# A change to a kernel

A Trainium2 kernel in raw Bass. Each change is traced through the code before it is run; then its result is given, and at the end why.

## The inputs

The reference program's inputs, by name, type and shape:

~~~text
x: float32 [4, 1024, 256]
ctx_1024: float32 [4, 77, 256]
mask_BxSxS2_bk1: bool [4, 1024, 77]
L0_attn_W_kv_down: float32 [256, 128]
L0_attn_W_k_up: float32 [128, 256]
L0_attn_W_v_up: float32 [128, 256]
L0_attn_W_q: float32 [256, 256]
L0_attn_W_q_rope: float32 [256, 32]
L0_attn_W_k_rope: float32 [128, 32]
L0_attn_W_o: float32 [256, 256]
L0_xattn_q_w: float32 [256, 256]
L0_xattn_q_b: float32 [256]
L0_xattn_k_w: float32 [256, 256]
L0_xattn_k_b: float32 [256]
L0_xattn_v_w: float32 [256, 256]
L0_xattn_v_b: float32 [256]
L0_ffn_Wr: float32 [8, 256]
L0_ffn_w1: float32 [8, 256, 512]
L0_ffn_w3: float32 [8, 256, 512]
L0_ffn_w2: float32 [8, 512, 256]
~~~

## The kernel

This version passes the check below. Parts that the changes do not touch are left out, as marked.

~~~python
from contextlib import ExitStack
import numpy as np
import concourse.bass as bass
from concourse import mybir
F32 = mybir.dt.float32
F32R = mybir.dt.float32r
BF16 = mybir.dt.bfloat16
U32 = mybir.dt.uint32
U8 = mybir.dt.uint8
ALU = mybir.AluOpType
ACT = mybir.ActivationFunctionType
AX = mybir.AxisListType
P = 128
B, T, D = 4, 1024, 256
NT = T // P
NH, HD, DR, DC = 16, 16, 32, 128
NS, NSP = 77, 96
E = 8
HG = 4
NG = NH // HG
F = 512
NB = 2 * B * T // P + E
CAP = B * T + P
# ... lines 24 to 29 stand in the diff
MASKED = -1e9 / X_SCALE
CAUSAL = -1e30
WIDE = 256
HALF = T // 2
W_KV, W_Q, W_QR, W_KU, W_VU, W_KR, W_O = 0, 256, 768, 896, 1152, 1408, 1472
W_COLS = 1984
PROJ = ([("x", c, h) for h in range(2) for c in range(2)] + [("qr", 0, h) for h in range(2)]
        + [("ckv", 0, h) for h in range(2)] + [("kr", 0, h) for h in range(2)]
        + [("q", c, h) for c in range(2) for h in range(2)] + [("k", c, h) for c in range(2) for h in range(2)] + [("v", 0, j) for j in range(4)])
N_PROJ = len(PROJ)
N_SPLIT = 14
SPLIT = [sum(name in ("x", "ckv", "q", "k") for name, _, _ in PROJ[:u]) for u in range(N_PROJ)]
ROPE = [u for u in range(N_PROJ) if PROJ[u][0] in ("qr", "kr")]
QK = [u for u in range(N_PROJ) if PROJ[u][0] in ("q", "k")]
VALUES = [u for u in range(N_PROJ) if PROJ[u][0] == "v"]
LAST_PE = ((0, 1), (2, 3), (4,), (5,), (6,), (7,), (8, 9), (10,), (11, 12), (13, 14), (15, 16), (17,))
LAST_ACT = ((0, 1), (2, 3), (), (4,), (6,), (7, 5), (), (10,), (11, 12), (13, 14, 8), (15, 16, 9), (17,))
ROPE_STEPS = ((), ((0, 0),), ((0, 1), (1, 0)), ((1, 1),), ((2, 0),), ((3, 0),), ((2, 1),), ((3, 1),))
S1_UNITS = ([(i, (h, h + 1)) for i in range(NT // 2) for h in range(0, HG, 2)]
            + [(i, (h,)) for i in range(NT // 2, NT) for h in range(HG)])
SECOND = NT // 2 * HG // 2
N_S1 = len(S1_UNITS) + 1
S2_STEPS = [(j, c) for j in range(NT) for c in range(2) if c == 1 or j < NT // 2]
N_S2 = len(S2_STEPS) * HG
N_PV = len(S2_STEPS)
DIAG = [u for u, (j, c) in enumerate(S2_STEPS) if j * P >= c * HALF]
LAG = 1
S1_TIME = [int(t) for t in np.cumsum([0] + [len(hs) * (i + 1) * P + 64 for i, hs in S1_UNITS] + [P])]
S2_TIME = [int(t) for t in np.cumsum([0] + [(c + 1) * HALF - max(j * P, c * HALF) + 64 for j, c in S2_STEPS for _ in range(HG)])]
# ... lines 59 to 65 left out
        self.eng, self.sem, self.base, self.per, self.n = eng, sem, base, per, 0
# ... lines 67 to 70 left out
def layer(nc, x, ctxT, mask, w_all, kwT, qw, vwT, qb, kb, vb, wrT, w1, w3, w2, ident, causal, before,
          numbers, filling, rope, out):
    ctx = ExitStack()
    with ctx:
        top = [16512]
        def at(name, shape, dt, offset=None):
            size = int(np.prod(shape[1:])) * mybir.dt.size(dt)
            if offset is None:
                offset = top[0]
                top[0] += (size + 63) // 64 * 64
            return nc.alloc_sbuf_tensor_at(name, shape, dt, offset=offset)
# ... lines 82 to 84 left out
        def sem(name):
            return ctx.enter_context(nc.semaphore(name))
# ... lines 87 to 92 left out
        one = at("one", [P, P], F32)
        num = at("num", [P, NB], F32)
        kept = top[0]
        cs = at("cs", [2 * DR, T], F32)
        wh = at("wh", [P, W_COLS], F32R)
        wl = at("wl", [P, W_COLS], F32R)
        m_all = at("m_all", [P, 2, B, NSP], F32)
        brow = at("brow", [P, B, NSP], F32)
        vall = at("vall", [NSP, B, D], F32)
        wr = at("wr", [P, 2, NSP], F32)
        vaug = at("vaug", [P, NT, NH, HD + 1], F32)
        nmax = at("nmax", [P, HG * NT], F32)
        nmaxT = at("nmaxT", [HG * NT, P], F32R)
        xa_at = top[0]
        xa = at("xa", [P, NT, D], F32)
        stg = at("stg", [P, 2, 2, HALF], F32R, xa_at)
        ckh = at("ckh", [P, T], F32R)
        ckl = at("ckl", [P, T], F32R)
        r2 = region(16384)
        oT = at("oT", [P, NG, T], F32, r2)
        r1 = region(32768)
# ... lines 114 to 126 stand in the diff
        att = at("att", [P, NT, D], F32, r1 + 8192)
        sc = at("sc", [P, NT, NS], F32, kbs_at)
        keep = at("keep", [P, NT, NS], F32, kbs_at + 2496)
        neg = at("neg", [P, NT, NS], F32, kbs_at + 2 * 2496)
        pxT = at("pxT", [NSP, NT, P], F32, kbs_at + 3 * 2496 + 640)
        after_kbs = top[0]
        px = at("px", [P, NT, NSP], F32)
        x2 = at("x2", [P, NT, W_ROW], F32)
        x2b = at("x2b", [P, NT, W_ROW], F32, r1 - NT * W_ROW * 4 // 64 * 64 - 64)
        ids = at("ids", [P, NT], F32)
        mk = at("mk", [P, NT, NS], U8)
        picks = at("picks", [P, NT, 2], F32)
        bef = at("bef", [P, P], F32)
        oh = at("oh", [P, 3, NT, E], F32)
        run_ = at("run_", [P, NT, E], F32)
        pos = at("pos", [P, NT, E], F32)
        sel = at("sel", [P, 2, NT, E], F32)
        slf = at("slf", [P, 2, NT], F32)
# ... lines 145 to 155 left out
        top8 = at("top8", [P, NT, E], F32)
        idx8 = at("idx8", [P, NT, E], U32)
        sl = at("sl", [P, 4, NT], F32)
        set_at = qs_at + 16384
        w_in = at("w_in", [P, W_COLS], F32, r1)
        cst_f = at("cst_f", [P, 2, P], F32, set_at + 13376)
        cxT = at("cxT", [P, 2, B * NS], F32, set_at)
        kw_s = at("kw_s", [P, 2, D], F32, set_at + 2560)
        qw_s = at("qw_s", [P, 2, D], F32, set_at + 4608)
        vw_s = at("vw_s", [P, 2, D], F32, set_at + 6656)
        kxT = at("kxT", [P, 2, B * NS], F32, set_at + 8704)
        bias_s = at("bias_s", [P, 4], F32, set_at + 11264)
        qb_b = at("qb_b", [P, 2, P], F32, set_at + 11328)
        vb_b = at("vb_b", [P, D], F32, set_at + 12352)
        ps = ctx.enter_context(nc.psum_tensor("ps", [P, 8, 512], F32))
        scr_q = nc.dram_tensor("scr_q", [B, 2, D, T], F32)
        scr_k = nc.dram_tensor("scr_k", [B, 2, D, T], F32)
        sums = nc.dram_tensor("sums", [2 * B * T + 2 * E * P, D], F32)
# ... lines 174 to 179 stand in the diff
        with nc.Block() as block:
            @block.sync
            def _(sp):
                sp.dma_start(w_in[:, :], w_all).then_inc(s_w, 16)
                sp.dma_start(idf[:, :], ident).then_inc(s_c, 16)
                sp.dma_start(cst_f[:, :, :], causal).then_inc(s_c, 16)
                sp.dma_start(cs[:, :], rope).then_inc(s_c, 16)
                sp.dma_start(bef[:, :], before).then_inc(s_c, 16)
                sp.dma_start(num[:, :], numbers[:, 0:NB]).then_inc(s_c, 16)
                sp.dma_start(exp_at[:, :], numbers[:, NB:NB + E]).then_inc(s_c, 16)
                sp.dma_start(ids[:, :], numbers[:, NB + E:]).then_inc(s_c, 16)
                sp.wait_ge(s_init, 1)
                sp.dma_start(wr[:, :, 0:E], wrT.rearrange("(c p) e -> p c e", p=P)).then_inc(s_c, 16)
            @block.scalar
            def _(act):
                act.dma_start(cxT[:, :, :], ctxT.rearrange("(c p) n -> p c n", p=P)).then_inc(s_cx, 16)
                act.dma_start(kw_s[:, :, :], kwT.rearrange("(c p) n -> p c n", p=P)).then_inc(s_cx, 16)
                act.dma_start(qw_s[:, :, :], qw.rearrange("(c p) n -> p c n", p=P)).then_inc(s_cx, 16)
                act.dma_start(vw_s[:, :, :], vwT.rearrange("(c p) n -> p c n", p=P)).then_inc(s_cx, 16)
                act.dma_start(bias_s[:, 0:2], qb).then_inc(s_cx, 16)
                act.dma_start(bias_s[:, 2:4], kb).then_inc(s_cx, 16)
                act.dma_start(vb_b[:, :], vb.rearrange("(o n) -> o n", o=1).to_broadcast([P, D])).then_inc(s_cx, 16)
                act.wait_ge(s_w, 16)
                act.activation(wh[:, :], w_in[:, :], ACT.Copy).then_inc(s_wh, 1)
            @block.gpsimd
            def _(pool):
                pool.dma_start(xa[:, :, :], x[0].rearrange("(t p) d -> p t d", p=P)).then_inc(s_x, 16)
                pool.dma_start(xs[E * CAP:ROWS], filling[E * P:]).then_inc(s_sc, 16)
                pool.memset(wr[:, :, :], 0.0).then_inc(s_init, 1)
                pool.memset(m_all[:, :, :, :], 0.0).then_inc(s_init, 1)
                pool.memset(vall[:, :, :], 0.0).then_inc(s_init, 1)
                pool.memset(vaug[:, :, :, HD:HD + 1], 1.0).then_inc(s_init, 1)
                pool.memset(px[:, :, :], 0.0).then_inc(s_init, 1)
# ... lines 213 to 218 stand in the diff
                dve.wait_ge(s_c, 128)
                dve.tensor_copy(cst_b[:, 0, :], idf[:, :]).then_inc(s_wl, 1)
                dve.tensor_copy(cst_b[:, 1:3, :], cst_f[:, :, :]).then_inc(s_wl, 1)
                dve.wait_ge(s_wh, 1)
                dve.tensor_tensor(wl[:, :], w_in[:, :], wh[:, :].bitcast(F32), ALU.subtract).then_inc(s_wl, 1)
        s_pr, s_ph, s_pl = sem("proj_ready"), sem("proj_high"), sem("proj_low")
        s_rr, s_rs, s_vc = sem("rope_psum_read"), sem("rope_done"), sem("v_copied")
        s_stg = [sem(f"stage{i}_saved") for i in range(2)]
        s_qk = [[sem(f"heads_set{p}_half{h}") for h in range(2)] for p in range(2)]
        s_kb = [sem(f"klow_half{h}") for h in range(2)]
        s_s1, s_s1r = sem("scores_for_max"), sem("max_taken")
        s_mx = sem("max_rows_placed")
        s_s2, s_exp, s_pv = sem("scores_ready"), sem("probs_ready"), sem("probs_used")
        s_oT, s_tri, s_seen = sem("heads_out_copied"), sem("later_keys_zeroed"), sem("pool_saw_probs")
        s_xr, s_mk = sem("residual_loaded"), sem("mask_loaded")
        s_t1, s_t1r = sem("attn_turned"), sem("attn_normed")
        s_t2, s_t2h, s_t2l = sem("attnT_ready"), sem("attnT_high"), sem("attnT_low")
        s_t3, s_t3r = sem("y_ready"), sem("y_added")
# ... lines 237 to 241 left out
        s_t7, s_t7r = sem("xy_ready"), sem("xy_added")
        s_ve2, s_pow2, s_ln2 = sem("var2_ready"), sem("rstd2_ready"), sem("x2_ready")
# ... lines 244 to 250 left out
        s_ones = [sem(f"ones_row_set{p}") for p in range(2)]
# ... lines 252 to 260 left out
        def s2_bank(n):
            return (4, 5, 2, 3)[n % 4] if n >= (NG - 1) * N_S2 or n % N_S2 >= LATE else 4 + n % 2
# ... lines 263 to 265 left out
        assert r1 - kept >= 4 * 2 * E * 2 * F and kas_at == r1 + 32768 and qs_at == r1 + 65536
        w13h = at("w13h", [P, E, 2, 2, F], F32R, kept)
        w13l = at("w13l", [P, E, 2, 2, F], F32R, r1)
        w2s = at("w2s", [P, E, F // P, D], F32, qs_at)
        top[0] = kbs_at
# ... lines 271 to 313 left out
        def over(n, k):
            return n > k if isinstance(n, int) else True
        def last(n):
            return isinstance(n, int) and n == NB - 1
# ... lines 318 to 323 left out
            steps(NB - 1, DEEP - 1, NB // DEEP - 1)
        def row0(eng, n):
            return eng.value_load(first[0:1, n:n + 1] if isinstance(n, int) else first[0:1, bass.ds(n, 1)],
                                  min_val=0, max_val=ROWS - P)
        with nc.Block() as block:
            @block.gpsimd
            def _(pool):
                def hold(before_):
                    pool.wait_ge(s_held, before_ + 1)
                    pool.tensor_tensor(mark[:, 1:2], nhalf[:, 0:1], nhalf[:, 0:1], ALU.mult).then_inc(s_held, 1)
                pool.tensor_tensor(mark[:, 1:2], nhalf[:, 0:1], nhalf[:, 0:1], ALU.mult).then_inc(s_held, 1)
                def rope_add(b, m):
                    pool.wait_ge(s_rr, b * 4 + m + 1)
                    pool.sem_inc(s_seen, 1)
                    pool.tensor_tensor(rt[:, m % 2, 2, :], rt[:, m % 2, 0, :], rt[:, m % 2, 1, :], ALU.add).then_inc(s_ra, 1)
                def rope_low(b, m):
                    cols = slice(m % 2 * HALF, (m % 2 + 1) * HALF)
                    pool.wait_ge(s_rh, b * 4 + m + 1)
                    pool.sem_inc(s_seen, 1)
                    pool.tensor_tensor(rs[:, m // 2 * 2 + 1, cols], rt[:, m % 2, 2, :], rs[:, m // 2 * 2, cols].bitcast(F32),
                                       ALU.subtract).then_inc(s_rs, 1)
                for m in range(4):
                    rope_add(0, m)
                    rope_low(0, m)
# ... lines 348 to 353 stand in the diff
                    pool.wait_ge(s_exp, (b * NG + g) * N_S2 + (u + 1) * HG)
                    pool.sem_inc(s_seen, 1)
                    pool.affine_select(pT[:, u % 2, :, 0:P], pT[:, u % 2, :, 0:P], pattern=[[0, HG], [1, P]], compare_op=ALU.is_ge,
                                       fill=zero, base=0, channel_multiplier=-1).then_inc(s_tri, 1)
                def batch(b, then):
                    for g in range(NG):
                        for n in range(len(DIAG)):
                            zero_later_keys(b, g, n)
                            if then and g == NG - 1:
                                for m, low_ in ROPE_STEPS[n]:
                                    (rope_low if low_ else rope_add)(b + 1, m)
                        if g == 0:
                            pool.wait_ge(s_sc, b * 2 * NT * 16 + 16)
                            pool.tensor_tensor(mark[:, 0:1], nhalf[:, 0:1], nhalf[:, 0:1], ALU.mult).then_inc(s_left, 1)
                    def power(k, hf, ready, done_sem):
                        half = slice(hf * NT // 2, (hf + 1) * NT // 2)
                        pool.wait_ge(ready, b * 2 + hf + 1)
                        pool.tensor_tensor(rstd[:, k, half], ve[:, k, half], nhalf[:, half], ALU.pow).then_inc(done_sem, 1)
                    power(0, 0, s_ve1, s_pow1)
                    power(0, 1, s_ve1, s_pow1)
                    if then:
                        for s in s_stg:
                            pool.wait_ge(s, (b + 1) * 64 + 64)
                        pool.sem_inc(s_seen, 1)
                        pool.dma_start(xa[:, :, :], x[bass.ds((b + 2) % B, 1)].rearrange("o (t p) d -> p (o t) d", p=P)
                                       ).then_inc(s_x, 16)
                    power(1, 0, s_ve2, s_pow2)
                    power(1, 1, s_ve2, s_pow2)
                    pool.wait_ge(s_meta, b * 2 + 2)
                    pool.wait_ge(s_x2b, b + 1)
                    pool.wait_ge(s_slot, b * 2 + 2)
                    hold(b)
                    for t in range(NT):
                        for k, rows in enumerate((x2, x2b)):
                            pool.indirect_dma_start(
                                out=xs[:, :], out_offset=bass.IndirectOffsetOnAxis(slots[:, k, t:t + 1], 0),
                                in_=rows[:, t, :], in_offset=None).then_inc(s_sc, 16)
                with pool.Fori(0, B - 1) as b:
                    batch(b, True)
                batch(B - 1, False)
                def send(n, d, uses):
                    pool.wait_ge(s_yc, n + 1)
                    hold(B + n)
                    pool.indirect_dma_start(out=sums[:, :], out_offset=bass.IndirectOffsetOnAxis(ib[:, d, :], 0),
                                            in_=yb[:, d, :], in_offset=None).then_inc(s_ys[d], 16)
                over_blocks(pool, send)
                for q in range(NQ):
                    if q % 2 == 0:
                        pool.wait_ge(s_z[q + 1], 16)
# ... lines 403 to 407 left out
            def _(sp):
                def load_heads(b, g, h, scr, dst, parts):
                    p, cols = g % 2, slice(h * HALF, (h + 1) * HALF)
                    for r, part in enumerate(parts):
                        src = scr[bass.ds(b, 1), part, g * HG * HD:(g + 1) * HG * HD, cols]
                        sp.dma_start(dst[r * HD:(r + 1) * HD, p, :, cols].bitcast(F32),
                                     src.rearrange("o (h r) n -> r (o h) n", r=HD)).then_inc(s_qk[p][h], 16)
                def load_q(b, g, h):
                    load_heads(b, g, h, scr_q, qs, (0, 1))
                def load_k(b, g, h):
                    load_heads(b, g, h, scr_k, kas, (0, 0))
                def load_klow(b, g, h):
                    cols = slice(h * HALF, (h + 1) * HALF)
                    for r in range(2):
                        src = scr_k[bass.ds(b, 1), 1, g * HG * HD:(g + 1) * HG * HD, cols]
                        sp.dma_start(kbs[r * HD:(r + 1) * HD, :, cols].bitcast(F32),
                                     src.rearrange("o (h r) n -> r (o h) n", r=HD)).then_inc(s_kb[h], 16)
                def place_rope(dst, part, sem_):
                    for h in range(2):
                        cols = slice(h * HALF, (h + 1) * HALF)
                        for k in range(2):
                            src = rs[:, part + (k if part == 0 else 0), cols].bitcast(F32)
                            sp.dma_start(dst[DR + k * DR:2 * DR + k * DR, :, cols].bitcast(F32),
                                         src.rearrange("p (o n) -> p o n", o=1).to_broadcast([DR, HG, HALF])
                                         ).then_inc(sem_[h], 16)
                def save_part(b, m):
                    name, c, h = PROJ[QK[m]]
                    sp.wait_ge(s_pl, b * N_SPLIT + 7 + m)
                    sp.sem_inc(s_spw, 1)
                    dst = (scr_q if name == "q" else scr_k)[bass.ds(b, 1), :, c * P:(c + 1) * P, h * HALF:(h + 1) * HALF]
# ... lines 438 to 444 stand in the diff
                    place_rope(qs[:, 0], 0, s_qk[0])
                    for m in range(6):
                        save_part(b, m)
                    sp.wait_ge(s_rs, b * 4 + 4)
                    sp.wait_ge(s_pr, b * N_PROJ + QK[3] + 1)
                    place_rope(kas[:, 0], 2, s_qk[0])
                    place_ones(0)
                    for m in range(6, 8):
                        save_part(b, m)
                    for s in s_stg:
                        sp.wait_ge(s, b * 64 + 64)
                    sp.sem_inc(s_spw, 1)
                    for h in range(2):
# ... lines 458 to 463 stand in the diff
                        sp.wait_ge(s_s2, b * NG * N_S2)
                        sp.sem_inc(s_spw, 1)
                    place_rope(qs[:, 1], 0, s_qk[1])
                    place_rope(kas[:, 1], 2, s_qk[1])
                    place_ones(1)
                    for h in range(2):
                        load_q(b, 1, h)
                        load_k(b, 1, h)
                    if not first:
                        sp.wait_ge(s_t7, b * NT)
                        sp.sem_inc(s_spw, 1)
                    place_rope(kbs, 3, s_kb)
                    for h in range(2):
                        load_klow(b, 0, h)
# ... lines 478 to 484 stand in the diff
                                sp.wait_ge(s_s2, (b * NG + g - 1) * N_S2 + (8 * HG if h == 0 else N_S2))
                                load_klow(b, g, h)
                                if g + 1 < NG:
                                    load_q(b, g + 1, h)
                                    load_k(b, g + 1, h)
                            if g == NG - 1:
                                sp.wait_ge(s_sc, b * 2 * NT * 16 + 16)
                                sp.sem_inc(s_spw, 1)
                                sp.dma_start(x2[:, :, 0:D], x[bass.ds(b, 1)].rearrange("o (t p) d -> p (o t) d", p=P)).then_inc(s_xr, 16)
                                sp.dma_start(mk[:, :, :], mask[bass.ds(b, 1)].rearrange("o (t p) n -> p (o t) n", p=P)).then_inc(s_mk, 16)
                    if then:
                        first_groups(b + 1, False)
                first_groups(0, True)
                with sp.Fori(0, B - 1) as b:
                    batch(b, True)
                batch(B - 1, False)
                def load_wide(e):
                    for k, w in enumerate((w1, w3)):
                        sp.dma_start(w13l[:, e, k, :, :].bitcast(F32), w[e].rearrange("(c p) f -> p c f", p=P)
                                     ).then_inc(s_wst[2 * e + k], 16)
                sp.wait_ge(s_pv, B * NG * N_PV)
# ... lines 506 to 513 left out
                for e in range(E):
                    n_e = sp.value_load(cnti[0:1, 2, e:e + 1].bitcast(U32), min_val=0, max_val=B * T)
# ... lines 516 to 544 left out
            def _(pe):
                def products(outp, terms, last=True, first=True):
                    for n, (a, w) in enumerate(terms):
                        ins = pe.matmul(outp, a, w, start=first and n == 0, stop=last and n == len(terms) - 1)
                    return ins
                def parts(ah, al, bh, bl):
                    return [(ah, bh), (al, bh), (ah, bl)]
                def wsl(o, n):
                    return wh[:, o:o + n], wl[:, o:o + n]
                def s1_unit(b, g, n):
                    slot, before_ = s1_slot(g, n)
                    if before_ is not None:
                        pe.wait_ge(s_s1r, b * NG * N_S1 + before_ + 1)
                    if g >= 2 and n < 2 and slot == 2:
                        pe.wait_ge(s_exp, (b * NG + g - 1) * N_S2)
                    if n < N_S1 - 1:
                        i, hs = S1_UNITS[n]
                        for bank, h in enumerate(hs if len(hs) == 2 else hs * 2):
                            k0 = bank * HALF if len(hs) == 1 else 0
# ... lines 564 to 571 stand in the diff
                        ins.then_inc(s_s1, 1)
                    else:
                        pe.wait_ge(s_s1r, b * NG * N_S1 + s1_at(g, n))
                        pe.transpose(ps[0:HG * NT, slot, 0:P], nmax[:, :], idf[:, :]).then_inc(s_s1, 1)
                def s2_unit(b, g, u, h):
                    n = g * N_S2 + u * HG + h
                    j, c = S2_STEPS[u]
                    q0, q1 = max(j * P, c * HALF), (c + 1) * HALF
                    w0 = min(q0, q1 - WIDE)
                    o = ps[:, s2_bank(n), 0:q1 - w0]
                    if g < NG - 1 and u * HG + h == LATE:
                        pe.wait_ge(s_s1r, b * NG * N_S1 + s1_at(g + 2, 0))
                    had = [m for m in range(n) if s2_bank(m) == s2_bank(n)]
# ... lines 585 to 591 stand in the diff
                    q0, q1 = max(j * P, c * HALF), (c + 1) * HALF
                    if u == 0 and g > 0:
                        pe.wait_ge(s_oT, b * NG + g)
                    if u in DIAG:
                        pe.wait_ge(s_tri, (b * NG + g) * len(DIAG) + DIAG.index(u) + 1)
                    else:
                        pe.wait_ge(s_exp, (b * NG + g) * N_S2 + (u + 1) * HG)
                    last = S2_STEPS.index((3, 0)) if c == 0 else N_PV - 1
                    for h in range(HG):
                        ins = pe.matmul(ps[h * 32:h * 32 + HD + 1, 6 + c, q0 - c * HALF:HALF],
                                        vaug[:, j, g * HG + h, :], pT[:, u % 2, h, 0:q1 - q0],
                                        start=j == 0, stop=u == last, tile_position=(0, h * 32))
                    ins.then_inc(s_pv, 1)
                freed = {"v": (s_vc, 4), "qr": (s_rr, 4), "kr": (s_rr, 4)}
                def proj(b, u, first=False):
                    name, c, h = PROJ[u]
                    cols = slice(h * HALF, (h + 1) * HALF)
                    ring = 6 if first else 2
# ... lines 610 to 632 left out
                        pe.wait_ge(s_pl, b * N_SPLIT + 6)
                        ins = products(o, parts(*wsl(W_KU + c * P, P), ckh[:, cols], ckl[:, cols]))
                    elif name == "qr":
                        pe.wait_ge(s_pl, b * N_SPLIT + 2 * (h + 1))
                        terms = []
                        for m in range(2):
                            terms += parts(*wsl(W_QR + m * 2 * DR, 2 * DR), xTh[:, m, cols], xTl[:, m, cols])
                        ins = products(o[0:2 * DR, :], terms)
                    elif name == "kr":
                        pe.wait_ge(s_pl, b * N_SPLIT + 6)
                        ins = products(o[0:2 * DR, :], parts(*wsl(W_KR, 2 * DR), ckh[:, cols], ckl[:, cols]))
                    else:
                        for t in range(2):
                            tok = slice((2 * h + t) * P, (2 * h + t + 1) * P)
                            vh, vl = wsl(W_VU, D)
                            ins = products(o[:, t * D:(t + 1) * D], [(ckh[:, tok], vh), (ckl[:, tok], vh), (ckh[:, tok], vl)])
                    ins.then_inc(s_pr, 1)
                def heads_here(b, g, h):
                    pe.wait_ge(s_qk[g % 2][h], b * 192 + (128 if g < 2 else 192))
                def first_maxima(b, n):
                    if n == 0:
                        pe.wait_ge(s_vc, b * 4 + 4)
                        if not isinstance(b, int) or b > 0:
                            pe.wait_ge(s_t3r, b * NT)
                        heads_here(b, 0, 0)
                    if n == SECOND:
                        heads_here(b, 0, 1)
                    s1_unit(b, 0, n)
                def attention(b, then):
                    def klow_here(g, h):
                        pe.wait_ge(s_kb[h], b * 160 + 64 + 32 * g)
                    def due(unit, k):
                        all_k = N_S2 - SPARE
                        return k >= FIRST and S1_TIME[unit] / S1_TIME[-1] <= S2_TIME[k] / S2_TIME[all_k]
                    for g in range(NG):
                        done = 0
                        if g == 0:
                            heads_here(b, 1, 0)
                            for done in range(AHEAD):
                                s1_unit(b, 1, done)
                            done = AHEAD
                        pe.wait_ge(s_mx, (b * NG + g + 1) * 16)
                        if g < 2:
                            pe.wait_ge(s_ones[g], b * 16 + 16)
                        klow_here(g, 0)
                        for u in range(N_PV):
                            if u == 8:
                                klow_here(g, 1)
                            for h in range(HG):
                                s2_unit(b, g, u, h)
                                k = u * HG + h
                                while g + 1 < NG and done < N_S1 and due(done, k):
                                    if done == 0:
                                        heads_here(b, g + 1, 0)
                                    if done == SECOND:
                                        heads_here(b, g + 1, 1)
                                    s1_unit(b, g + 1, done)
                                    done += 1
                                assert k < LATE or g + 1 == NG or done == N_S1
                            if then and g == NG - 1:
# ... lines 693 to 698 left out
                        assert g + 1 == NG or done == N_S1
                def batch(b, then):
                    attention(b, then)
                    def fill(*units):
                        if then:
                            for n in units:
                                first_maxima(b + 1, n)
                    pe.wait_ge(s_oT, b * NG + NG)
                    for t in range(NT + 2):
                        if t < NT:
                            if then and t < 2:
# ... lines 710 to 712 left out
                            for g in range(NG):
# ... lines 714 to 723 left out
                        if then and t >= NT:
# ... lines 725 to 735 left out
                    def turn(src, ready, done_sem, copied, between_=()):
                        for t in range(NT):
# ... lines 738 to 743 left out
                            if then and t == 3:
# ... lines 745 to 763 left out
                    for t in range(NT):
# ... lines 765 to 767 left out
                        pe.matmul(ps[:, 2 + t % 2, 0:D], pxT[:, t, :],
                                  vall[:, bass.ds(b, 1), :].rearrange("p o n -> p (o n)"),
                                  start=True, stop=True).then_inc(s_t7, 1)
# ... lines 771 to 784 left out
                    pe.matmul(ps[:, 1, 0:NT * E], one[:, :], picked, start=True, stop=True).then_inc(s_cnt, 1)
                    fill(*range(BEFORE_COUNTS, N_S1))
                    pe.wait_ge(s_cr, b * 2 + 2)
                for u in range(N_PROJ):
# ... lines 789 to 794 left out
                    for m in range(2):
                        ins = pe.matmul(ps[:, c, 0:B * NS], kw_s[:, m, c * P:(c + 1) * P], cxT[:, m, :],
                                        start=m == 0, stop=m == 1)
                    ins.then_inc(s_xk, 1)
                for b in range(B):
                    for m in range(2):
                        ins = pe.matmul(ps[0:NS, 2 + b, 0:D], cxT[:, m, b * NS:(b + 1) * NS], vw_s[:, m, :],
                                        start=m == 0, stop=m == 1)
                    ins.then_inc(s_xk, 1)
                pe.wait_ge(s_xk_read, 2)
                for c in range(2):
                    for q in range(2):
                        ins = pe.matmul(ps[:, c, 0:B * NS], qw_s[:, q, c * P:(c + 1) * P], kxT[:, q, :],
                                        start=q == 0, stop=q == 1)
                    ins.then_inc(s_xm, 1)
                pe.wait_ge(s_qbb, 2)
                pe.wait_ge(s_xm_read, 1)
                for q in range(2):
# ... lines 813 to 820 stand in the diff
                pe.wait_ge(s_own, 1)
                def turn_rows(n, d, uses):
                    p = d % 2
                    pe.wait_ge(s_xb[d], (uses + 1) * 16)
                    for c in range(2):
                        ins = pe.transpose(ps[:, p, c * P:(c + 1) * P], xb[:, d, c * P:(c + 1) * P], idf[:, :])
                    ins.then_inc(s_xt, 1)
                def expert(n):
                    return pe.value_load(owner[0:1, n:n + 1] if isinstance(n, int) else owner[0:1, bass.ds(n, 1)],
                                         min_val=0, max_val=E - 1)
                def wide(w, e, *at_):
                    return w[(slice(None), bass.ds(e, 1)) + at_ + (slice(None),)].rearrange("p o f -> p (o f)")
                def y_block(n, p, e):
                    pe.wait_ge(s_hc, n + 1)
                    if over(n, 0):
                        pe.wait_ge(s_yc, n)
                    else:
                        pe.wait_ge(s_w2, E * 16)
# ... lines 839 to 841 left out
                def block_steps(n, d, uses):
# ... lines 843 to 848 left out
                    for bank, part, done in ((2, 0, s_h1), (4, 1, s_h3)):
                        terms = [(a, w, c) for c in range(2) for a, w in ((xbh, w13h), (xbl, w13h), (xbh, w13l))]
                        for k, (a, w, c) in enumerate(terms):
                            ins = pe.matmul(ps[:, bank + p, :], a[:, p, c, :], wide(w, e, part, c), start=k == 0, stop=k == len(terms) - 1)
# ... lines 853 to 865 left out
            def _(act):
                def proj(b, u, first=False):
                    name, c, h = PROJ[u]
                    cols = slice(h * HALF, (h + 1) * HALF)
                    def high(dst):
                        act.wait_ge(s_pr, b * N_PROJ + u + 1)
# ... lines 872 to 876 left out
                    elif name in "qk":
                        m = QK.index(u)
# ... lines 879 to 885 left out
                    elif name == "v":
                        act.wait_ge(s_pr, b * N_PROJ + u + 1)
                        act.activation(vaug[:, 2 * h:2 * h + 2, :, 0:HD],
                                       proj_bank(u, first).rearrange("p (t h d) -> p t h d", t=2, h=NH), ACT.Copy).then_inc(s_vc, 1)
                def batch(b, then):
                    for g in range(NG):
                        for u, (j, c) in enumerate(S2_STEPS):
                            q0, q1 = max(j * P, c * HALF), (c + 1) * HALF
                            w0 = min(q0, q1 - WIDE)
                            if g * N_PV + u >= 2:
                                act.wait_ge(s_pv, b * NG * N_PV + g * N_PV + u - 1)
                            for h in range(HG):
                                n = g * N_S2 + u * HG + h
                                act.wait_ge(s_s2, b * NG * N_S2 + n + 1)
                                act.activation(pT[:, u % 2, h, 0:q1 - q0], ps[:, s2_bank(n), q0 - w0:q1 - w0], ACT.Exp,
                                               scale=ATT_SCALE).then_inc(s_exp, 1)
                            if then and g == NG - 1:
                                for m in LAST_ACT[u]:
                                    proj(b + 1, m)
                        act.wait_ge(s_pv, (b * NG + g + 1) * N_PV)
# ... lines 906 to 914 left out
                    if then:
                        proj(b + 1, VALUES[0])
                        proj(b + 1, VALUES[1])
                    def copies(ready, dst, done_sem, between_=()):
                        for t in range(NT):
# ... lines 920 to 922 left out
                            if then and t == 3:
# ... lines 924 to 937 left out
                for u in range(N_PROJ):
# ... lines 939 to 974 left out
                for q in range(NQ):
                    act.dma_start(z2[:, q, :, :], sums[B * T + q * QT * P:B * T + (q + 1) * QT * P].rearrange(
# ... lines 977 to 983 left out
            def _(dve):
                def proj(b, u, first=False):
# ... lines 986 to 995 left out
                    elif name in "qk":
                        m = QK.index(u)
                        low(stg[:, m % 2, 1, :], stg[:, m % 2, 0, :])
                    elif name in ("qr", "kr"):
                        m = ROPE.index(u)
                        dve.wait_ge(s_pr, b * N_PROJ + u + 1)
                        if m >= 2:
                            dve.wait_ge(s_rs, b * 4 + m - 1)
# ... lines 1004 to 1006 left out
                def maxima(b, g, n):
                    slot, _ = s1_slot(g, n)
                    dve.wait_ge(s_s1, b * NG * N_S1 + s1_at(g, n) + 1)
                    if n < N_S1 - 1:
                        i, hs = S1_UNITS[n]
                        k = hs[0] * NT + i
                        if len(hs) == 2:
                            dve.tensor_reduce(nmax[:, k:k + NT + 1:NT], ps[:, slot:slot + 2, 0:(i + 1) * P],
                                              AX.X, ALU.max, negate=True).then_inc(s_s1r, 1)
                        else:
                            dve.tensor_reduce(nmax[:, k:k + 1],
                                              ps[:, slot:slot + 2, :].rearrange("p s n -> p (s n)")[:, 0:(i + 1) * P],
                                              AX.X, ALU.max, negate=True).then_inc(s_s1r, 1)
                    else:
                        if g > 0:
                            dve.wait_ge(s_mx, (b * NG + g) * 16)
                        dve.tensor_copy(nmaxT[:, :], ps[0:HG * NT, slot, 0:P]).then_inc(s_s1r, 1)
                def batch(b, then):
                    step = Steps(dve, s_dve, b, DVE_STEPS)
                    m = 0
                    def maxima_to(end):
                        nonlocal m
                        while then and m < end:
                            maxima(b + 1, 0, m)
                            m += 1
                    for g in range(1, NG):
                        for n in range(N_S1):
                            maxima(b, g, n)
                    if then:
# ... lines 1036 to 1039 left out
                    dve.wait_ge(s_s2, (b + 1) * NG * N_S2)
# ... lines 1041 to 1109 left out
                    for t in range(NT):
                        dve.wait_ge(s_t7, b * NT + t + 1)
# ... lines 1112 to 1117 left out
                        if t == NT // 2 + 2:
                            norm(1, 0, x2, s_pow2, s_ln2)
                    variance(1, 1, s_ve2)
                    maxima_to(7)
                    norm(1, 1, x2, s_pow2, s_ln2)
# ... lines 1123 to 1168 left out
                    for k, rows in enumerate((x2, x2b)):
                        dve.tensor_tensor(rows[:, :, D:D + 1], top8[:, :, k:k + 1], g_of, ALU.mult)
                        dve.tensor_scalar(rows[:, :, D + 1], ids[:, :], float(k * B * T), None, ALU.add).then_inc(s_meta, 1)
# ... lines 1172 to 1178 left out
                    step(dve.tensor_scalar(ids[:, :], ids[:, :], float(T), None, ALU.add))
# ... lines 1180 to 1182 left out
                    for e in range(E):
                        ins = dve.tensor_tensor_scan(run_[:, :, e], one[:, 0:NT], tot[:, :, e], taken[:, e:e + 1], ALU.mult, ALU.add)
# ... lines 1185 to 1202 left out
                for u in range(N_PROJ):
# ... lines 1204 to 1207 left out
                dve.wait_ge(s_init, 8)
# ... lines 1209 to 1212 left out
                for b in range(B):
                    dve.wait_ge(s_xk, 3 + b)
                    dve.tensor_tensor(vall[0:NS, b, :], ps[0:NS, 2 + b, 0:D], vb_b[0:NS, :],
                                      ALU.add).then_inc(s_xm_read, 1)
                for c in range(2):
                    dve.wait_ge(s_xm, c + 1)
                    dve.tensor_copy(m_all[:, c, :, 0:NS],
                                    ps[:, c, 0:B * NS].rearrange("p (b n) -> p b n", b=B)).then_inc(s_xm_read, 1)
                dve.wait_ge(s_xm, 3)
                dve.tensor_copy(brow[:, :, 0:NS],
                                ps[:, 2, 0:B * NS].rearrange("p (b n) -> p b n", b=B)).then_inc(s_xm_read, 1)
# ... lines 1224 to 1237 left out
                step(dve.tensor_tensor_scan(cnt[:, 1, :], one[:, 0:E], cnt[:, 0, :], 0.0, ALU.mult, ALU.add))
# ... lines 1239 to 1305 left out
def rope_tables():
    inv = (np.float32(1.0) / np.power(np.float32(10000.0), np.arange(0, DR, 2, dtype=np.float32) / np.float32(DR))).astype(np.float32)
    ang = np.outer(np.arange(T, dtype=np.float32), inv).astype(np.float32)
    c, s = np.cos(ang).astype(np.float32).T, np.sin(ang).astype(np.float32).T
# ... lines 1310 to 1312 left out
def kernel(**inputs):
# ... lines 1314 to 1319 left out
    numbers[:, NB + E:] = np.arange(T, dtype=np.float32).reshape(NT, P).T
    filling = np.zeros((2 * E * P, W_ROW), np.float32)
    filling[:, D + 1] = 2 * B * T + np.arange(2 * E * P)
# ... lines 1323 to 1327 left out
    arrays = {
        "x": a["x"], "ctxT": a["ctx_1024"].transpose(2, 0, 1).reshape(D, B * NS), "mask": a["mask_BxSxS2_bk1"],
        "w_all": w_all, "kwT": a["L0_xattn_k_w"].T, "qw": a["L0_xattn_q_w"], "vwT": a["L0_xattn_v_w"].T,
        "qb": a["L0_xattn_q_b"].reshape(2, P).T, "kb": a["L0_xattn_k_b"].reshape(2, P).T, "vb": a["L0_xattn_v_b"], "wrT": a["L0_ffn_Wr"].T,
        "ident": np.eye(P, dtype=np.float32), "causal": np.stack([tri, tri.T], 1),
# ... lines 1333 to 1338 left out
    args["out"] = nc.dram_tensor("out", (B, T, D), F32, kind="ExternalOutput").ap()
# ... lines 1340 to 1342 left out
~~~

## The check

Each version is built for the chip and then run in the instruction-level simulator with its race detector on. The run must end, and the outputs must be finite and agree with the reference within bounds. A version can fail by a data race, a semaphore race, a deadlock, NaN or inf, wrong values, a read of memory that it has not written, or a refusal by the build. The simulator fills memory that was never written with NaN and refuses most reads of bytes that still belong to an earlier tile.

## Change 1, to the kernel above

~~~diff
--- before.py
+++ after.py
@@ -24,6 +24,7 @@
 ROWS = E * CAP + E * P
 W_ROW = D + 2
 KROWS = 2 * (HD + DR)
+MROW = P - 1
 ATT_SCALE = 1.0 / float(np.sqrt(HD + DR))
 X_SCALE = 1.0 / 16.0
 EPS = 1e-5
@@ -114,13 +115,13 @@
         rs = at("rs", [DR, 4, T], F32R, r1 + 16384)
         pT = at("pT", [P, 2, HG, HALF], F32, r1)
         kas_at = region(32768)
-        kas = at("kas", [KROWS + 1, 2, HG, T], F32R, kas_at)
+        kas = at("kas", [P, 2, HG, T], F32R, kas_at)
         xTh = at("xTh", [P, 2, T], F32R, kas_at)
         xTl = at("xTl", [P, 2, T], F32R, kas_at + 8192)
         qs_at = region(32768)
-        qs = at("qs", [KROWS + 1, 2, HG, T], F32R, qs_at)
+        qs = at("qs", [P, 2, HG, T], F32R, qs_at)
         kbs_at = region(16384)
-        kbs = at("kbs", [KROWS, HG, T], F32R, kbs_at)
+        kbs = at("kbs", [P, HG, T], F32R, kbs_at)
         rt = at("rt", [DR, 2, 3, HALF], F32, qs_at)
         x1T = at("x1T", [P, 2, NT, P], F32, r1)
         x2T = at("x2T", [P, 2, NT, P], F32, r1)
@@ -174,6 +175,7 @@
         xs = nc.dram_tensor("xs", [ROWS, W_ROW], F32)
         s_x, s_sc = sem("x_loaded"), sem("rows_sorted")
         s_w, s_cx, s_c = sem("w_loaded"), sem("ctx_loaded"), sem("consts_loaded")
+        s_zero = sem("unused_rows_zeroed")
         s_wh, s_wl, s_init = sem("w_high_done"), sem("w_low_done"), sem("init_done")
         s_qbb, s_xk, s_xk_read = sem("qb_spread"), sem("xk_ready"), sem("xk_read")
         s_xm, s_xm_read = sem("xm_ready"), sem("xm_read")
@@ -213,6 +215,8 @@
                 pool.memset(one[:, :], 1.0).then_inc(s_init, 1)
                 pool.memset(taken[:, :], 0.0).then_inc(s_init, 1)
                 pool.memset(nhalf[:, :], -0.5).then_inc(s_init, 1)
+                for unused in (qs[KROWS:P, 0, :, :], kas[KROWS:P, 1, :, :], kbs[KROWS:P, :, :]):
+                    pool.memset(unused.bitcast(F32), 0.0).then_inc(s_zero, 1)
             @block.vector
             def _(dve):
                 dve.memset(ps[:, 6:8, :], 0.0).then_inc(s_wl, 1)
@@ -348,6 +352,9 @@
                 for s in s_stg:
                     pool.wait_ge(s, 64)
                 pool.dma_start(xa[:, :, :], x[1].rearrange("(t p) d -> p t d", p=P)).then_inc(s_x, 16)
+                pool.wait_ge(s_xm, 3)
+                pool.wait_ge(s_xm_read, B + 3)
+                pool.memset(qs[KROWS:P, 1, :, :].bitcast(F32), 0.0).then_inc(s_zero, 1)
                 zero = pool.to_reg(0.0)
                 def zero_later_keys(b, g, n):
                     u = DIAG[n]
@@ -438,7 +445,7 @@
                     sp.dma_start(dst.rearrange("o s p n -> p (o s) n"), stg[:, m % 2, :, :].bitcast(F32)
                                  ).then_inc(s_stg[m % 2], 16)
                 def place_ones(p):
-                    sp.dma_start(kas[KROWS:KROWS + 1, p, :, :].bitcast(F32), one[0:HG * T // P, :]).then_inc(s_ones[p], 16)
+                    sp.dma_start(kas[MROW:P, p, :, :].bitcast(F32), one[0:HG * T // P, :]).then_inc(s_ones[p], 16)
                 def first_groups(b, first):
                     sp.wait_ge(s_rs, b * 4 + 2)
                     sp.sem_inc(s_spw, 1)
@@ -458,6 +465,7 @@
                         load_q(b, 0, h)
                         load_k(b, 0, h)
                     if first:
+                        sp.wait_ge(s_zero, 3)
                         sp.wait_ge(s_xm, 3)
                         sp.wait_ge(s_xm_read, B + 3)
                     else:
@@ -478,7 +486,7 @@
                 def batch(b, then):
                     for g in range(NG):
                         sp.wait_ge(s_s1r, b * NG * N_S1 + s1_at(g + 1, 0))
-                        sp.dma_start(qs[KROWS:KROWS + 1, g % 2, :, :].bitcast(F32),
+                        sp.dma_start(qs[MROW:P, g % 2, :, :].bitcast(F32),
                                      nmaxT[:, :].bitcast(F32)).then_inc(s_mx, 16)
                         if g >= 1:
                             for h in range(2):
@@ -564,8 +572,8 @@
                             k1 = min(k0 + HALF, (i + 1) * P)
                             diag = k1 == (i + 1) * P
                             n_k = max(k1 - k0, WIDE)
-                            ins = pe.matmul(ps[:, slot + bank, 0:n_k], qs[0:KROWS, g % 2, h, i * P:(i + 1) * P],
-                                            kas[0:KROWS, g % 2, h, k0:k0 + n_k], start=True, stop=not diag)
+                            ins = pe.matmul(ps[:, slot + bank, 0:n_k], qs[0:MROW, g % 2, h, i * P:(i + 1) * P],
+                                            kas[0:MROW, g % 2, h, k0:k0 + n_k], start=True, stop=not diag)
                             if diag and bank == 1:
                                 for own in range(0 if len(hs) == 2 else 1, 2):
                                     ins = pe.matmul(ps[:, slot + own, i * P - k0:k1 - k0], idb, mask_q, start=False, stop=True)
@@ -585,7 +593,7 @@
                     if had:
                         pe.wait_ge(s_exp, b * NG * N_S2 + had[-1] + 1)
                     pe.matmul(o, kas[:, g % 2, h, j * P:(j + 1) * P], qs[:, g % 2, h, w0:q1], start=True, stop=False)
-                    pe.matmul(o, kbs[:, h, j * P:(j + 1) * P], qs[0:KROWS, g % 2, h, w0:q1],
+                    pe.matmul(o, kbs[0:MROW, h, j * P:(j + 1) * P], qs[0:MROW, g % 2, h, w0:q1],
                               start=False, stop=True).then_inc(s_s2, 1)
                 def pv_step(b, g, u):
                     j, c = S2_STEPS[u]
@@ -813,8 +821,10 @@
                     ins = pe.matmul(ps[:, 2, 0:B * NS], qb_b[:, q, :], kxT[:, q, :], start=q == 0, stop=q == 1)
                 ins.then_inc(s_xm, 1)
                 pe.wait_ge(s_xm_read, B + 3)
+                pe.wait_ge(s_zero, 3)
                 for n in range(N_S1):
                     first_maxima(0, n)
+                pe.wait_ge(s_zero, 4)
                 with pe.Fori(0, B - 1) as b:
                     batch(b, True)
                 batch(B - 1, False)
~~~

### Trace

1. The hunks in order.
- `MROW = P - 1` = 127; `KROWS` = 2·(16+32) = 96.
- `kas`, `qs` go from 97 partitions to 128 and `kbs` from 96 to 128, at the same offsets.
- New semaphore `s_zero`.
- First block, Pool: three memsets to zero, on `qs[96:128, 0]`, `kas[96:128, 1]`, `kbs[96:128]`, each `s_zero` +1.
- Second block, Pool: waits on `s_xm` 3 and `s_xm_read` 7, then a memset of `qs[96:128, 1]`, `s_zero` +1.
- `place_ones` writes `kas` row 127 in place of row 96.
- SP waits on `s_zero` 3 in `first_groups(0, True)`.
- The `nmaxT` DMA writes `qs` row 127 in place of row 96.
- The `s1_unit` matmul contracts rows 0..126 of `qs` and `kas`.
- `s2_unit`: the first matmul, unchanged in text, now contracts 128 rows; the second takes rows 0..126 of `kbs` and `qs`.
- PE waits on `s_zero` 3 before `first_maxima(0, n)` and on 4 after.

2. Space and legality. Bytes per partition do not depend on the partition count: `kas` and `qs` are 2·4·1024·4 = 32768 bytes, `kbs` 16384, equal to their regions. The memsets are SBUF operands on GpSimd, starting at partition 96 and spanning 32. Both matmul operands start at partition 0 with 127 or 128 rows, within the array. Whether the build accepts an F32 memset into a float32r tensor that a matmul reads, the Trainium skill does not say; no verdict is built on it.

3. Counts on `s_zero`. Increments 1 to 3 come from the first block, increment 4 from the second. Can the wait for 3 be met by increment 4? The fourth memset is issued after `pool.wait_ge(s_xm_read, B + 3)`, which follows projections, the `s_stg` wait at 64 and the cross-attention setup, in the block after the other three, on the same Pool queue. The Trainium skill, "GPSIMD Engine Reference", says each Q7 core runs its share of instructions in turn and that an instruction completes when all cores are done. So memset 4 cannot complete ahead of 1 to 3. The wait for 4 needs every increment. Memset 4 depends on `s_xm` 3 and `s_xm_read` 7, which PE and DVE raise before `first_maxima`, so no cycle forms.

4. `qs` parity 0 (bytes 0..16383 of `qs_at`). The alias `rt` has DR = 32 partitions, so it never reaches rows 96..127. PE first reads rows 0..126 after `pe.wait_ge(s_zero, 3)`. Row 127 is rewritten by the `nmaxT` DMA after `sp.wait_ge(s_s1r, ... s1_at(1, 0))`, which DVE reaches only after PE's score units, themselves behind that wait. Rows 96..126 stay zero through all batches, since `w2s` is loaded after `s_pv` reaches its total. Closed.

5. `qs` parity 1 (`set_at = qs_at + 16384`). It holds `cxT`, `kw_s`, `qw_s`, `vw_s`, `kxT`, `bias_s`, `qb_b`, `vb_b`, `cst_f` on all partitions. Does memset 4 land while they are read? `s_xm` 3 marks the last PE matmul on `qb_b` and `kxT`; `s_xm_read` 7 = 4 `vall` adds + 2 `m_all` copies + 1 `brow` copy, covering `vb_b`. `cst_f` is read in the first block. The first PE read, `s1_unit(b, 1, done)` in `attention`, stands behind `pe.wait_ge(s_zero, 4)`. SP's loads into parity 1 write rows 0..95 only, disjoint from the memset. The row-127 DMA for g = 1 waits on `s_s1r` values that follow those units. Every edge has its wait.

6. `kas` parity 1. The memset covers row 127, which `place_ones(1)` also writes. `sp.wait_ge(s_zero, 3)` precedes `place_ones(1)` on SP, and a DMA is issued only after the sequencer's wait. No printed tensor aliases bytes 16384..32767 of `kas_at` except `w13l`, since r1 + 65536 reaches to `qs_at`; it is loaded after `s_pv` reaches its total. Rows 96..126 are zero under the name `kas`.

7. `kas` parity 0. The element offset of parity 0 is bytes 0..16383 of `kas_at`. `xTh` sits at `kas_at` (2·1024·4 = 8192 bytes) and `xTl` at `kas_at + 8192`, both on 128 partitions. Writers under the name `kas`, parity 0:
- `load_k`: rows 0..15 and 16..31.
- `place_rope(kas[:, 0], 2, ...)`: rows 32..63 and 64..95.
- `place_ones(0)`: row 127.
- The memset tuple lists `kas[KROWS:P, 1, :, :]` only.

Who writes rows 96..126 of `kas[:, 0]` before the first read? No line does. First trip: b = 0, g = 0, n = 0, `S1_UNITS[0]` = (0, (0, 1)), bank 0, h = 0, k0 = 0, k1 = 128, n_k = 256. The matmul reads `kas[0:127, 0, 0, 0:256]`, bytes 0..1023 on partitions 0..126. On partitions 96..126 those bytes are `xTh[:, 0, 0:256]`. Unit n = 1 has h = 2, bytes 8192 onward, which are `xTl`. Before the change the read stopped at row 95 and row 96 was written as `kas`.

The lines that fill `xTh` and `xTl` are left out; the printed `qr` projection reads them over the full contraction, so they are written under those names beforehand. The arithmetic would survive: `qs` rows 96..126 are zero and the x parts are finite. The read itself takes bytes whose last writer is another tensor, and the simulator refuses most reads of bytes that still belong to an earlier tile. The same holds at g = 2 and in every later batch, where `proj(b + 1, ...)` refills `xTh` and `xTl`.

8. Is that read also a race? In batch 0, PE waited on `s_pl` up to 6 in the projections, after the x halves were split. The refill of `xTh` for b + 1 runs on ACT at g = 3, after `act.wait_ge(s_s2, ...)` for group 3 units, so after all PE reads of group 2, and DVE's refill of `xTl` follows ACT's. The accesses are ordered; the fault is ownership, not timing.

9. `kbs` rows 96..126. Batch 0 reads the zeros of memset 3 behind the `s_zero` waits. After attention, `sc`, `keep` and `neg` occupy `kbs_at` + 0, 2496, 4992 on 128 partitions, 2464 bytes each. `pxT` has 96 partitions and stays clear. In batch 1 `load_klow` and `place_rope(kbs, 3, s_kb)` rewrite rows 0..95 only, so `kbs[0:127, 0, 0:128]` reads bytes of `sc` on rows 96..126, provided the left-out lines fill `sc` on all its partitions. A second foreign read of the same kind, one batch later.

10. Values. In the first `s2_unit` matmul, row 127 gives ones times the negated maximum, as row 96 did; rows 96..126 add zero. `s1_unit` and the `kbs` matmul stop at row 126 and leave the maximum out. The sums are unchanged.

11. Weighing. Semaphores, ordering and values close in steps 3 to 6, 8 and 10. Step 7 shows a read, on every schedule, of `kas` rows 96..126 in parity 0 that only `xTh` and `xTl` have written; it comes at the first score matmul of batch 0, ahead of the `kbs` case in step 9. A pass would need the simulator to let such a read through for tensors placed at fixed offsets, and a build refusal over the F32 memsets remains an open chance. The forecast is a refused read at `kas[0:MROW, 0, 0, 0:256]` in `first_maxima(0, 0)`.

Verdict before the run: it reads memory that it has not written, or goes out of bounds (chance of passing: 30 in 100).

### Result

The version failed with a data race.

~~~text
RaceCondition: Serialization hazard (Pool instruction with Q7 core 6 writing SBUF partitions 96-111 then Pool instruction with Q7 core 0 writing SBUF partitions 96-111): the earlier instruction is Pool instruction #14 and engine Pool is only synchronized with Pool instructions through #4 when the current instruction issues; two Q7 cores both reading, or both writing, the same 16 SBUF partitions at the same time can corrupt data and hang the Pool engine (seen on trn2 hardware). Make the Pool engine wait for the earlier instruction's completion before it issues the current one.
Earlier instruction:
I-157 :  PL Memset out=[dt.float32@nhalf_52_set:[[8, 128], [1, 8]]] mode=Const constant=3204448256  update:S[init_done]++1
Current instruction:
I-158 :  PL Memset out=[dt.float32@qs_76_set+786432:[[8192, 32], [1, 4096]]] mode=Const constant=0  update:S[unused_rows_zeroed]++1
~~~

## Trying a fix

Memset #14 writes all partitions of `nhalf`, so Q7 core 6 takes partitions 96-111. I-158 writes `qs[KROWS:P, 0]`; cores are counted from its start partition 96, so core 0 takes the same 16. Pool is synchronized with itself only through #4, and the added `for unused in ...` loop has no wait between. `nhalf` raises `s_init` to 8: five printed memsets, then `one`, `taken`, `nhalf`. Waiting for 8 before the loop covers all eight at once. The next Pool instruction, `mark`, covers all partitions after the loop, and memset 4 starts at 96 after `mark`. For these the patch also awaits `s_zero` 3 and `s_held` 1. The affine selects already follow memset 4 through PE's `s_zero` 4, `s_s2` and `s_exp`.

~~~diff
--- before.py
+++ after.py
@@ -216,6 +216,8 @@
                 pool.memset(taken[:, :], 0.0).then_inc(s_init, 1)
                 pool.memset(nhalf[:, :], -0.5).then_inc(s_init, 1)
+                pool.wait_ge(s_init, 8)
                 for unused in (qs[KROWS:P, 0, :, :], kas[KROWS:P, 1, :, :], kbs[KROWS:P, :, :]):
                     pool.memset(unused.bitcast(F32), 0.0).then_inc(s_zero, 1)
+                pool.wait_ge(s_zero, 3)
             @block.vector
             def _(dve):
@@ -355,4 +357,5 @@
                 pool.wait_ge(s_xm, 3)
                 pool.wait_ge(s_xm_read, B + 3)
+                pool.wait_ge(s_held, 1)
                 pool.memset(qs[KROWS:P, 1, :, :].bitcast(F32), 0.0).then_inc(s_zero, 1)
                 zero = pool.to_reg(0.0)
~~~

Each change between operands starting at partitions 0 and 96 now has a completion wait or an existing chain. Every new wait counts increments issued earlier by Pool, so none closes a cycle; the wait on `s_zero` 3 also orders increment 4 after the first three. The risk is the hidden reads: rows 96..126 of `kas[:, 0]` hold `xTh` and `xTl`, and those of `kbs` later hold mask scores. They are likely finite, ordered, and multiplied by zero rows of `qs`, so a pass is likelier. Chance of passing: 77 in 100.

The patched version read memory that it had not written, or went out of bounds.

~~~text
RuntimeError: Attempt to read data for sbuf tensor kas_73 (id: 30) accessed memory that's potentially conflicting with
  - xTh_74 (line 82, 
~~~

### A second try, on top of the first

The run gets past the first try's race and reaches the fault it hid, found by step 7; the message is cut after `xTh_74`. It names a `kas` read over bytes of `xTh`. The widened matmuls read `kas` rows 96..126 in parity 0, which no line writes as `kas`, while every batch's projections refill `xTh` and `xTl` there. A repair that keeps the widened matmuls and this overlay must write these rows per batch, after the q projections and before PE reads them. Parity 1 already holds zeros there, so SP can copy them beside `place_rope(kas[:, 0], ...)`, behind `s_zero` 3. Step 9 shows the same slip in `kbs`: `sc`, `keep` and `neg` overlay it, so that copy goes after the `s_t7` wait. Each copy needs its own semaphore, awaited by PE.

~~~diff
--- before.py
+++ after.py
@@ -256,4 +256,5 @@
         s_dve, s_spw = sem("dve_step"), sem("sync_waits_met")
         s_ones = [sem(f"ones_row_set{p}") for p in range(2)]
+        s_kz, s_bz = sem("keys_unused_rows"), sem("klow_unused_rows")
         s_ra, s_rh = sem("rope_added"), sem("rope_high")
         DVE_STEPS = 1 + NT + 5 + 9 + 4 + 1 + 1 + 4 + 1
@@ -458,4 +459,8 @@
                     sp.wait_ge(s_rs, b * 4 + 4)
                     sp.wait_ge(s_pr, b * N_PROJ + QK[3] + 1)
+                    if first:
+                        sp.wait_ge(s_zero, 3)
+                    sp.dma_start(kas[KROWS:MROW, 0, :, :].bitcast(F32),
+                                 kas[KROWS:MROW, 1, :, :].bitcast(F32)).then_inc(s_kz, 16)
                     place_rope(kas[:, 0], 2, s_qk[0])
                     place_ones(0)
@@ -469,5 +474,4 @@
                         load_k(b, 0, h)
                     if first:
-                        sp.wait_ge(s_zero, 3)
                         sp.wait_ge(s_xm, 3)
                         sp.wait_ge(s_xm_read, B + 3)
@@ -484,4 +488,6 @@
                         sp.wait_ge(s_t7, b * NT)
                         sp.sem_inc(s_spw, 1)
+                    sp.dma_start(kbs[KROWS:MROW, :, :].bitcast(F32),
+                                 kas[KROWS:MROW, 1, :, :].bitcast(F32)).then_inc(s_bz, 16)
                     place_rope(kbs, 3, s_kb)
                     for h in range(2):
@@ -663,4 +669,5 @@
                 def first_maxima(b, n):
                     if n == 0:
+                        pe.wait_ge(s_kz, b * 16 + 16)
                         pe.wait_ge(s_vc, b * 4 + 4)
                         if not isinstance(b, int) or b > 0:
@@ -686,4 +693,5 @@
                         if g < 2:
                             pe.wait_ge(s_ones[g], b * 16 + 16)
+                            pe.wait_ge(s_bz, b * 16 + 16)
                         klow_here(g, 0)
                         for u in range(N_PV):
~~~

Both row ranges are now written under the name PE reads, once per batch. The copies follow the waits that already guard the rope rows, and PE's waits bring each semaphore to 16 per batch before its reads, so refills of `xTh` and `sc` stay ordered. Row 127 stays separate. The risk is a left-out tensor laid over rows 96..126 of `qs` or of `kas` parity 1, or a hidden reader not covered; a pass is somewhat likelier. Chance of passing: 70 in 100.

The patched version passed the check.

The pass confirms that the zero copies cure the refused read in `kas` and that the Pool race is gone; the patched version was not run on a chip. The `kbs` copy and the waits on `s_zero` 3 and `s_held` 1 were not tested alone. That memset 4 needs `s_held` 1 is not shown. Between `mark` and memset 4, `rope_low` waits on `s_rh`; if the left-out lines raise that only after `s_ra`, a Pool instruction later than `mark` has already completed, and the wait is redundant. The zero copies answer the check's rule on ownership. Rows 96..126 of `qs` are zero, so the copies change no sum as long as the bytes they replace are finite, which also rests on left-out lines. "Each copy needs its own semaphore" is too strong: `s_qk` and `s_kb` with raised counts would also serve. That every batch refills `xTh` rests on left-out lines. The change is kept, at two more DMAs per batch.

## Why change 1 failed

Two rules decide the case. The first is the message's: two Q7 cores may not both write the same 16 partitions at once. The Trainium skill, "GPSIMD Engine Reference", states that consecutive Pool instructions are no barrier between cores. In the kernel before the change the printed Pool memsets all start at partition 0, which likely kept each group on one core. The overlap can corrupt data and hang Pool, as seen on trn2.

The second rule is the check's: most reads under one tensor's name are refused where the bytes still belong to another tensor, even when the accesses are ordered and the values would be multiplied by zero. Before the change the score matmuls read rows 0..95, and row 96 in the first `s2_unit` matmul. All of them are written under the names `kas`, `qs` and `kbs` in each batch, so what `xTh`, `xTl` and `sc` left above them was never read.

The trace in hindsight. No step set the first new memset beside its predecessor on Pool. Step 2 noted "starting at partition 96 and spanning 32" and judged legality only. Step 3 cited the GpSimd page for "each Q7 core runs its share of instructions in turn", used it only for the order of completions on `s_zero`, and passed over that page's warning that program order is no barrier between cores.

Step 4 is false in ending "Closed": it treats the very memset that raced, and looks only at aliases and at later reads and writes, not at the Pool instruction before it. Step 11 is false in saying that ordering closes. Its refused read was real but second in line: the race was reported first, and the read over `xTh` showed once the race was gone. Steps 7 and 8 deserve the credit, since they named the rows, the alias and ownership as the fault.

Step 9 predicted the same for `kbs` one batch later. The patched version copies zeros into both places in one patch, so no run shows whether the `kbs` read alone would have been refused.

To carry over. When a change adds a Pool compute instruction, compare its operands with those of the instructions before and after it on that queue. Where the start partitions differ, so that two cores would both read or both write the same 16 partitions, check that the earlier one's completion is awaited, directly, through a chain of waits or by an explicit drain, even where the tensors are disjoint. When it widens a read, check also that every added row is written under that tensor's name after each reuse of its bytes.
